# A change to a kernel

A Trainium2 kernel in Tile. Each change is traced through the code before it is run; then its result is given, and at the end why.

## The inputs

From the reference program:

~~~python
kernel_name = 'mk_recurrent_d1_jaxref_r8_4b7ec9'
def setup_inputs(seed: int=0):
    np.random.seed(seed)
    _w = jnp.asarray
    def _L0_attn_setup():
        import jax, jax.numpy as jnp
        import numpy as np
        import math
        B, L, D, H = (32, 64, 512, 32)
        HD = D // H
        key = jax.random.key(seed)
        ks = jax.random.split(key, 9)
        s = 1.0 / math.sqrt(D)
        return {'x': jax.random.normal(ks[0], (B, L, D), jnp.float32), 'Wq': jax.random.normal(ks[1], (D, D), jnp.float32) * s, 'bq': jax.random.normal(ks[2], (D,), jnp.float32) * s, 'Wk': jax.random.normal(ks[3], (D, D), jnp.float32) * s, 'bk': jax.random.normal(ks[4], (D,), jnp.float32) * s, 'Wv': jax.random.normal(ks[5], (D, D), jnp.float32) * s, 'bv': jax.random.normal(ks[6], (D,), jnp.float32) * s, 'Wo': jax.random.normal(ks[7], (D, D), jnp.float32) * s, 'bo': jax.random.normal(ks[8], (D,), jnp.float32) * s}
    _L0_attn_in = _L0_attn_setup()
    def _L0_ffn_setup():
        import jax, jax.numpy as jnp
        import numpy as np
        BATCH, TOK, DIM, OUT = (4, 256, 512, 512)
        E, R, TOP_K = (8, 16, 2)
        SCALING = 16.0 / R
        key = jax.random.key(seed)
        ks = jax.random.split(key, 6)
        return {'x': jax.random.normal(ks[0], (BATCH, TOK, DIM), dtype=jnp.float32), 'W_base': jax.random.normal(ks[1], (OUT, DIM), dtype=jnp.float32) / np.sqrt(DIM), 'b_base': jax.random.normal(ks[2], (OUT,), dtype=jnp.float32) * 0.01, 'W_gate': jax.random.normal(ks[3], (E, DIM), dtype=jnp.float32) * 0.01, 'A': jax.random.normal(ks[4], (E, R, DIM), dtype=jnp.float32) / np.sqrt(DIM), 'B': jax.random.normal(ks[5], (OUT, OUT // OUT * R * 0 + R), dtype=jnp.float32)[None].repeat(E, 0) * 0.0 + jax.random.normal(ks[5], (E, OUT, R), dtype=jnp.float32) * 0.02}
    _L0_ffn_in = _L0_ffn_setup()
    _d = {'L0_attn_x': _L0_attn_in['x'], 'L0_attn_Wq': _L0_attn_in['Wq'], 'L0_attn_bq': _L0_attn_in['bq'], 'L0_attn_Wk': _L0_attn_in['Wk'], 'L0_attn_bk': _L0_attn_in['bk'], 'L0_attn_Wv': _L0_attn_in['Wv'], 'L0_attn_bv': _L0_attn_in['bv'], 'L0_attn_Wo': _L0_attn_in['Wo'], 'L0_attn_bo': _L0_attn_in['bo'], 'L0_ffn_W_base': _L0_ffn_in['W_base'], 'L0_ffn_b_base': _L0_ffn_in['b_base'], 'L0_ffn_W_gate': _L0_ffn_in['W_gate'], 'L0_ffn_A': _L0_ffn_in['A'], 'L0_ffn_B': _L0_ffn_in['B']}
    _x0 = _d['L0_attn_x']
    _d['L0_attn_x'] = jax.random.normal(jax.random.fold_in(jax.random.key(seed), 1), (2, 1024, 512), dtype=_x0.dtype)
    del _x0
    return _d
~~~

## The kernel

This version passes the check below.

~~~python
from contextlib import ExitStack
import concourse.bass as bass
import concourse.tile as tile
from concourse import mybir
from concourse.masks import make_identity
from concourse._compat import with_exitstack
F32 = mybir.dt.float32
BF16 = mybir.dt.bfloat16
I32 = mybir.dt.int32
AF = mybir.ActivationFunctionType
ALU = mybir.AluOpType
AX = mybir.AxisListType
PSUM = bass.MemoryType.PSUM
PE = mybir.EngineType.PE
P = 128
D = 512
H = 32
HD = 16
HP = 32
VS = HD + 1
VW = H * VS + HP - VS
NG = H // 4
KC = D // P
E = 8
R = 16
ER = E * R
LN_EPS = 1e-5
NEG = -3.0e38
Z_LOW, Z_HIGH = 1.0e-20, 1.0e20
@with_exitstack
def attn_gated_block(ctx: ExitStack, tc: tile.TileContext, *args):
    nc = tc.nc
    flag = ctx.enter_context(tc.tile_pool(name="flag", bufs=1))
    sound = flag.tile([1, 1], I32, name="sound")
    with ExitStack() as direct_ctx:
        direct(direct_ctx, tc, sound, *args)
    n = nc.values_load(sound[0:1, 0:1])
    with tc.If(n < P):
        with ExitStack() as general_ctx:
            general(general_ctx, tc, *args)
def direct(ctx, tc, sound, x, wq, wk, wv, wo, wb, wa, wg, wB, bq, bk, bv, bo, bb, out):
    nc = tc.nc
    NB, L, _ = x.shape
    C = 512
    NC = L // C
    TT = C // P
    cst = ctx.enter_context(tc.tile_pool(name="cst", bufs=1))
    sb = ctx.enter_context(tc.tile_pool(name="sb", bufs=2))
    small = ctx.enter_context(tc.tile_pool(name="small", bufs=3))
    ps_s = ctx.enter_context(tc.tile_pool(name="ps_s", bufs=2, space=PSUM))
    ps_mm = ctx.enter_context(tc.tile_pool(name="ps_mm", bufs=2, space=PSUM))
    ps_av = ctx.enter_context(tc.tile_pool(name="ps_av", bufs=2, space=PSUM))
    def load_x(b, i, tag):
        xt = sb.tile([P, D], F32, tag=tag, bufs=4 if tag == "x" else 2, name=f"{tag}_{b}_{i}")
        nc.sync.dma_start(out=xt, in_=x[b, i * P : (i + 1) * P, :])
        return xt
    first = [load_x(0, i, "x") for i in range(TT)]
    def load_w(src, cols, name, eng, o0=0):
        t = cst.tile([P, KC, cols], F32, name=name)
        eng.dma_start(
            out=t, in_=src.rearrange("(kc p) o -> p kc o", p=P)[:, :, o0 : o0 + cols]
        )
        return t
    def load_b(src, name):
        t = cst.tile([P, D], F32, name=name)
        nc.sync.dma_start(out=t, in_=src.partition_broadcast(P))
        return t
    def load_bT(src, name):
        t = cst.tile([P, KC], F32, name=name)
        nc.scalar.dma_start(out=t, in_=src.rearrange("(kc p) -> p kc", p=P))
        return t
    bq_sb = load_bT(bq, "bq_sb")
    bk_sb = load_bT(bk, "bk_sb")
    wq_sb, wk_sb = [], []
    for oc in range(KC):
        wq_sb.append(load_w(wq, P, f"wq_sb{oc}", nc.scalar if oc == 0 else nc.sync, oc * P))
        wk_sb.append(load_w(wk, P, f"wk_sb{oc}", nc.scalar if oc == 0 else nc.sync, oc * P))
        if oc == 0:
            wv_sb = load_w(wv, D, "wv_sb", nc.sync)
            bv_sb = load_b(bv, "bv_sb")
    wag_sb = cst.tile([P, KC, ER + E], F32, name="wag_sb")
    nc.sync.dma_start(out=wag_sb[:, :, 0:ER], in_=wa.rearrange("(kc p) o -> p kc o", p=P))
    nc.sync.dma_start(out=wag_sb[:, :, ER:], in_=wg.rearrange("(kc p) o -> p kc o", p=P))
    wb_sb = load_w(wb, D, "wb_sb", nc.sync)
    wB_sb = cst.tile([P, D], F32, name="wB_sb")
    nc.sync.dma_start(out=wB_sb, in_=wB)
    bb_sb = load_b(bb, "bb_sb")
    wo_sb = load_w(wo, D, "wo_sb", nc.sync)
    bo_sb = load_b(bo, "bo_sb")
    ident = cst.tile([P, P], F32, name="ident")
    make_identity(nc, ident)
    mhalf = cst.tile([P, 1], F32, name="mhalf")
    nc.gpsimd.memset(mhalf, -0.5)
    half = cst.tile([P, 2], F32, name="half")
    for par in range(2):
        nc.vector.tensor_reduce(
            half[:, par : par + 1],
            ident.rearrange("p (s a d) -> p a s d", a=2, d=HD)[:, par],
            AX.XY,
            ALU.add,
        )
    causal = cst.tile([P, P], F32, name="causal")
    nc.gpsimd.memset(causal, 1.0)
    nc.gpsimd.affine_select(
        out=causal, in_=causal, compare_op=ALU.is_ge, fill=0.0, base=0,
        pattern=[[1, P]], channel_multiplier=-1,
    )
    rev = cst.tile([P, E], F32, name="rev")
    nc.gpsimd.iota(
        rev, pattern=[[-1, E]], base=E, channel_multiplier=0,
        allow_small_or_imprecise_dtypes=True,
    )
    ones = cst.tile([P, 1], F32, name="ones")
    nc.gpsimd.memset(ones, 1.0)
    n_groups = NB * KC * NC * 2
    rc_all = cst.tile([P, n_groups, TT, 4], F32, name="rc_all")
    MM = 0.853
    TR = 0.06
    xns, xnTs, kTs, qTs, vs, gs, otoks = {}, {}, {}, {}, {}, {}, {}
    def mm_tile(name):
        return ps_mm.tile([P, D], F32, tag="mm", name=name)
    def norm_task(b, c):
        for t in range(TT):
            i = c * TT + t
            xt = first[t] if (b, c) == (0, 0) else load_x(b, i, "x")
            st = small.tile([P, 6], F32, tag="st", name="st")
            nc.vector.bn_stats(out=st, in_=xt)
            mv = small.tile([P, 2], F32, tag="mv", name="mv")
            nc.vector.bn_aggr(out=mv, in_=st)
            ve = small.tile([P, 1], F32, tag="ve", name="ve")
            nc.vector.tensor_scalar(ve, mv[:, 1:2], LN_EPS, None, ALU.add)
            rstd = small.tile([P, 1], F32, tag="rstd", name="rstd")
            nc.gpsimd.tensor_tensor(rstd, ve, mhalf, ALU.pow)
            nc.vector.tensor_scalar(xt, xt, mv[:, 0:1], rstd, ALU.subtract, ALU.mult)
            xns[b, i] = xt
        yield 0.0
    def turn_task(b, c):
        xnT = sb.tile([P, KC, C], F32, tag="xnT", bufs=3, name=f"xnT_{b}_{c}")
        xnTs[b, c] = xnT
        for t in range(TT):
            xn = xns.pop((b, c * TT + t))
            pt = mm_tile("pt_x")
            for k in range(KC):
                nc.tensor.transpose(pt[:, k * P : (k + 1) * P], xn[:, k * P : (k + 1) * P], ident)
            nc.scalar.copy(
                xnT[:, :, t * P : (t + 1) * P], pt.rearrange("p (k t) -> p k t", k=KC)
            )
            yield 4 * TR
    def qk_task(b, oc, c):
        xnT = xnTs[b, c]
        pq = mm_tile("pq")
        for k in range(KC):
            nc.tensor.matmul(
                pq, lhsT=wq_sb[oc][:, k, :], rhs=xnT[:, k, :], start=k == 0, stop=k == KC - 1
            )
            if k < KC - 1:
                yield MM
        qT = sb.tile([P, 2, C], F32, tag="qT", bufs=3, name=f"qT_{b}_{oc}_{c}")
        for par in range(2):
            nc.vector.tensor_scalar(
                qT[:, par], pq, bq_sb[:, oc : oc + 1], half[:, par : par + 1], ALU.add, ALU.mult
            )
        qTs[b, oc, c] = qT
        yield MM
        pk = mm_tile("pk")
        for k in range(KC):
            nc.tensor.matmul(
                pk, lhsT=wk_sb[oc][:, k, :], rhs=xnT[:, k, :], start=k == 0, stop=k == KC - 1
            )
            if k < KC - 1:
                yield MM
        kT = sb.tile([P, C], F32, tag="kT", bufs=4, name=f"kT_{b}_{oc}_{c}")
        nc.vector.tensor_scalar(kT, pk, bk_sb[:, oc : oc + 1], None, ALU.add)
        kTs[b, oc, c] = kT
        yield MM
    def project(ps, b, i, w, stop=True):
        xnT, t = xnTs[b, i // TT], i % TT
        for k in range(KC):
            nc.tensor.matmul(
                ps,
                lhsT=xnT[:, k, t * P : (t + 1) * P],
                rhs=w[:, k, :],
                start=k == 0,
                stop=stop and k == KC - 1,
            )
            if k < KC - 1:
                yield
    def v_task(b, i):
        pv = mm_tile("pv")
        for _ in project(pv, b, i, wv_sb):
            yield MM
        v = sb.tile([P, VW], F32, tag="v", bufs=12, name=f"v_{b}_{i}")
        vh = v[:, 0 : H * VS].rearrange("p (h r) -> p h r", h=H)
        nc.gpsimd.memset(vh[:, :, HD : HD + 1], 1.0)
        nc.gpsimd.memset(v[:, H * VS : VW], 0.0)
        nc.vector.tensor_add(
            vh[:, :, 0:HD],
            pv.rearrange("p (h r) -> p h r", h=H),
            bv_sb.rearrange("p (h r) -> p h r", h=H),
        )
        vs[b, i] = v
        yield MM
    def routed(hl):
        lg = hl[:, :, ER : ER + E]
        def each(name):
            return small.tile([P, TT], F32, tag=name, bufs=1, name=name)
        def every(name):
            return small.tile([P, TT, E], F32, tag=name, bufs=1, name=name)
        def over(t):
            return t.unsqueeze(2).to_broadcast([P, TT, E])
        mx = each("mx")
        nc.vector.tensor_reduce(mx, lg, AX.X, ALU.max)
        pr = every("pr")
        nc.vector.tensor_tensor(pr, lg, over(mx), ALU.subtract)
        nc.scalar.activation(pr, pr, AF.Exp)
        z = each("z")
        nc.vector.tensor_reduce(z, pr, AX.X, ALU.add)
        nc.vector.reciprocal(z, z)
        nc.vector.tensor_tensor(pr, pr, over(z), ALU.mult)
        def top(p, n):
            m = each(f"m{n}")
            nc.vector.tensor_reduce(m, p, AX.X, ALU.max)
            key = every(f"key{n}")
            nc.vector.tensor_tensor(key, p, over(m), ALU.is_equal)
            nc.vector.tensor_tensor(
                key, key, rev.unsqueeze(1).to_broadcast([P, TT, E]), ALU.mult
            )
            k = each(f"k{n}")
            nc.vector.tensor_reduce(k, key, AX.X, ALU.max)
            nc.vector.tensor_tensor(key, key, over(k), ALU.is_equal)
            nc.vector.tensor_tensor(key, key, over(m), ALU.mult)
            return m, key
        m1, r1 = top(pr, 1)
        nc.vector.tensor_tensor(pr, pr, r1, ALU.subtract)
        m2, r2 = top(pr, 2)
        nc.vector.tensor_add(m1, m1, m2)
        nc.vector.reciprocal(m1, m1)
        nc.vector.tensor_add(r1, r1, r2)
        nc.vector.tensor_tensor(r1, r1, over(m1), ALU.mult)
        hw = sb.tile([P, TT, ER], F32, tag="hw", bufs=1, name="hw")
        nc.vector.tensor_tensor(
            hw.rearrange("p t (e r) -> p t e r", e=E),
            hl[:, :, 0:ER].rearrange("p t (e r) -> p t e r", e=E),
            r1.unsqueeze(3).to_broadcast([P, TT, E, R]),
            ALU.mult,
        )
        return hw
    hws, hwTs, routed_at, now = {}, {}, {}, [0]
    def route_task(b, c):
        hl = sb.tile([P, TT, ER + E], F32, tag="hl", bufs=1, name="hl")
        for t in range(TT):
            ph = mm_tile("ph")[:, 0 : ER + E]
            for _ in project(ph, b, c * TT + t, wag_sb):
                yield MM * (ER + E) / D
            nc.scalar.copy(hl[:, t], ph)
            yield MM * (ER + E) / D
        hws[b, c] = routed(hl)
        routed_at[b, c] = now[0]
    def route_turn_task(b, c):
        pt = mm_tile("pt_h")
        hw = hws.pop((b, c))
        for t in range(TT):
            nc.tensor.transpose(pt[:, t * P : t * P + P], hw[:, t], ident)
        hwTs[b, c] = sb.tile([P, TT, P], F32, tag="hwT", bufs=2, name="hwT")
        nc.scalar.copy(hwTs[b, c].rearrange("p t k -> p (t k)"), pt)
        yield 4 * TR
    def gate_task(b, i):
        pb = mm_tile("pb")
        for _ in project(pb, b, i, wb_sb, stop=False):
            yield MM
        yield MM
        nc.tensor.matmul(
            pb, lhsT=hwTs[b, i // TT][:, i % TT], rhs=wB_sb, start=False, stop=True
        )
        gt = sb.tile([P, D], F32, tag="g", bufs=8, name=f"g_{b}_{i}")
        nc.vector.tensor_add(gt, pb, bb_sb)
        sg = sb.tile([P, D], F32, tag="tmp", name="sg")
        nc.scalar.activation(sg, gt, AF.Tanh, scale=0.5)
        nc.gpsimd.tensor_scalar(sg, sg, 0.5, 0.5, ALU.mult, ALU.add)
        nc.gpsimd.tensor_tensor(gt, gt, sg, ALU.mult)
        gs[b, i] = gt
        yield MM
    def post_task(b, oc, c, par, avs):
        if (b, c) not in otoks:
            otoks[b, c] = sb.tile([P, TT, D], F32, tag="otok", name=f"otok_{b}_{c}")
        pt4 = mm_tile("pt_o").rearrange("p (t h r) -> p t h r", t=TT, h=4)
        for t in range(TT):
            nc.tensor.transpose(
                pt4[:, t].rearrange("p h r -> p (h r)"), avs[:, t * P : t * P + P], ident
            )
        rc = rc_all[:, ((b * KC + oc) * NC + c) * 2 + par]
        nc.vector.reciprocal(rc, pt4[:, :, :, HD])
        heads = otoks[b, c].rearrange("p t (o s a d) -> p t o s a d", o=KC, s=4, a=2)
        nc.vector.tensor_tensor(
            heads[:, :, oc, :, par, :],
            pt4[:, :, :, 0:HD],
            rc.unsqueeze(3).to_broadcast([P, TT, 4, HD]),
            ALU.mult,
        )
        yield 4 * TR
    def turned(otok, t, k0, k1):
        pt = mm_tile("pt_y")
        for k in range(k0, k1):
            nc.tensor.transpose(pt[:, k * P : k * P + P], otok[:, t, k * P : k * P + P], ident)
        oT = sb.tile([P, KC, P], F32, tag="oT", name="oT")
        nc.scalar.copy(
            oT[:, k0:k1].rearrange("p k t -> p (k t)"), pt[:, k0 * P : k1 * P]
        )
        return oT
    def out_task(b, c):
        oTs, xs = {}, {}
        for t in range(TT + 1):
            if t < TT:
                oTs[t] = turned(otoks[b, c], t, 0, KC)
                xs[t] = load_x(b, c * TT + t, "xr")
                yield 4 * TR
            if t > 0:
                i = c * TT + t - 1
                oT = oTs.pop(t - 1)
                po = mm_tile("po")
                for k in range(KC):
                    nc.tensor.matmul(
                        po, lhsT=oT[:, k, :], rhs=wo_sb[:, k, :], start=k == 0, stop=k == KC - 1
                    )
                    if k < KC - 1:
                        yield MM
                xt = xs.pop(t - 1)
                y = sb.tile([P, D], F32, tag="tmp", name="y")
                nc.vector.tensor_add(y, po, bo_sb)
                nc.gpsimd.tensor_tensor(y, y, gs.pop((b, i)), ALU.mult)
                nc.gpsimd.tensor_tensor(y, y, xt, ALU.add)
                nc.sync.dma_start(out=out[b, i * P : (i + 1) * P, :], in_=y)
                yield MM
    bases = {}
    def most_task(b, c):
        oTs = {}
        for t in range(TT + 1):
            i = c * TT + t
            if t < TT:
                oTs[t] = turned(otoks[b, c], t, 0, KC - 1)
                bases[i] = load_x(b, i, "x")
                yield 3 * TR
            if t > 0:
                oT = oTs.pop(t - 1)
                po = mm_tile("po")
                for k in range(KC - 1):
                    nc.tensor.matmul(
                        po, lhsT=oT[:, k, :], rhs=wo_sb[:, k, :], start=k == 0, stop=k == KC - 2
                    )
                    if k < KC - 2:
                        yield MM
                y = sb.tile([P, D], F32, tag="tmp", name="y")
                nc.vector.tensor_add(y, po, bo_sb)
                nc.gpsimd.tensor_tensor(y, y, gs[b, i - 1], ALU.mult)
                nc.gpsimd.tensor_tensor(bases[i - 1], bases[i - 1], y, ALU.add)
                yield MM
    def rest_task(b, c):
        oTs = {}
        for t in range(TT + 1):
            if t < TT:
                oTs[t] = turned(otoks[b, c], t, KC - 1, KC)
                yield TR
            if t > 0:
                i = c * TT + t - 1
                po = mm_tile("po")
                nc.tensor.matmul(
                    po, lhsT=oTs.pop(t - 1)[:, KC - 1], rhs=wo_sb[:, KC - 1], start=True, stop=True
                )
                y = sb.tile([P, D], F32, tag="tmp", name="y")
                nc.vector.tensor_tensor(y, po, gs.pop((b, i)), ALU.mult)
                nc.vector.tensor_tensor(y, y, bases[i], ALU.add)
                nc.sync.dma_start(out=out[b, i * P : (i + 1) * P, :], in_=y)
                yield MM
    def in_range(g0, g1):
        flat = rc_all[:, g0:g1].rearrange("p g t h -> p (g t h)")
        low = sb.tile([P, D], F32, tag="tmp", name="low")[:, 0 : (g1 - g0) * TT * 4]
        nc.vector.tensor_scalar(low, flat, 1.0 / Z_HIGH, None, ALU.is_ge)
        nc.vector.scalar_tensor_tensor(low, flat, 1.0 / Z_LOW, low, ALU.is_le, ALU.mult)
        return low
    first_fine = small.tile([P, 1], F32, tag="first_fine", bufs=1, name="first_fine")
    def test_task():
        nc.vector.tensor_reduce(first_fine, in_range(0, n_groups - 2), AX.X, ALU.min)
        yield 0.0
    def unit_steps(c):
        k0 = c * TT
        steps = []
        for par in range(2):
            steps += [[(par, kt, 0, C, 0)] for kt in range(k0 + 1)]
            steps.append([(par, k0 + 1, P, C - P, 0), (par, k0 + 3, C - P, P, C - P)])
        steps.append([(par, k0 + 2, 2 * P, 2 * P, 2 * P * par) for par in range(2)])
        return steps
    units = [(b, oc, c) for b in range(NB) for oc in range(KC) for c in range(NC)]
    plan, starts = [], {}
    for u in units:
        starts[u] = len(plan)
        steps = unit_steps(u[2])
        plan += [(u, s, n == 0, n == len(steps) - 1) for n, s in enumerate(steps)]
    tasks = []
    for b in range(NB):
        for c in range(NC):
            s0 = starts[b, 0, c]
            tasks.append((s0 - 9, -9, norm_task(b, c), 0.0))
            tasks.append((s0 - 2, -9, turn_task(b, c), 16 * TR))
            for oc in range(KC):
                u = units.index((b, oc, c))
                after = starts[units[u - 2]] if u > 2 else -9
                tasks.append((starts[b, oc, c] - 1, after, qk_task(b, oc, c), 8 * MM))
            for t in range(TT):
                use = s0 + 4 * c + (1, 2, 5 + 4 * c, 2)[t]
                after = starts[b, 0, 0] + 2 if b and c else -9
                tasks.append((use, after, v_task(b, c * TT + t), 4 * MM))
            done = starts[b, KC - 1, c] + len(unit_steps(c))
            tasks.append((done - 16, -9, route_task(b, c), TT * KC * MM * (ER + E) / D))
            tasks.append(
                (done - 12, lambda n, u=(b, c): n > routed_at.get(u, n) + 1, route_turn_task(b, c), 4 * TR)
            )
            for t in range(TT):
                ready = lambda n, u=(b, c): u in hwTs
                tasks.append((done - 11 + 2 * t, ready, gate_task(b, c * TT + t), 5 * MM))
            if (b, c) != (NB - 1, NC - 1):
                late = min(len(plan) - 1, done + 14)
                tasks.append((late, done + 2, out_task(b, c), 16 * (TR + MM)))
            else:
                before = starts[b, KC - 1, c] + 2
                tasks.append((len(plan) - 1, before, test_task(), 0.0))
                tasks.append((len(plan) - 1, before, most_task(b, c), 12 * (TR + MM)))
                tasks.append((len(plan) + 1, len(plan) + 1, rest_task(b, c), 4 * (TR + MM)))
    tasks.sort(key=lambda x: x[0])
    total = sum(x[3] for x in tasks if x[0] < len(plan))
    early = sum(x[3] for x in tasks if x[0] <= 0)
    spent = 0.0
    urgent, active = [], []
    def released(x, n):
        return x[1](n) if callable(x[1]) else x[1] <= n
    def fill(n):
        nonlocal spent
        now[0] = n
        while urgent and urgent[0][0] <= n:
            for _ in urgent.pop(0)[1]:
                pass
        share = early + (total - early) * (n + 1) / len(plan)
        while tasks:
            task = active[0] if active else next((x for x in tasks if released(x, n)), None)
            if task is None:
                return
            must = task[0] <= n + 1 or any(x[0] <= n + 1 for x in tasks)
            if not must and spent >= share:
                return
            active[:] = [task]
            try:
                cost = next(task[2])
            except StopIteration:
                tasks.remove(task)
                active.clear()
                continue
            spent += cost
    avs_now = {}
    def scores(n):
        (b, oc, c), pieces, _, _ = plan[n]
        ss = [ps_s.tile([P, 2, C], F32, tag="s", name=f"s{p}") for p in range(2)]
        for m, (par, kt, q0, w, col) in enumerate(pieces):
            kT = kTs[b, oc, kt // TT]
            for s in range(4):
                rows = slice(32 * s, 32 * s + 32)
                nc.tensor.matmul(
                    ss[s // 2][:, s % 2, col : col + w],
                    lhsT=kT[rows, kt % TT * P : kt % TT * P + P],
                    rhs=qTs[b, oc, c][rows, par, q0 : q0 + w],
                    start=m == 0,
                    stop=m == len(pieces) - 1,
                )
        pt = sb.tile([P, 4, C], F32, tag="pt", name="pt")
        for pair in range(2):
            nc.scalar.activation(pt[:, 2 * pair : 2 * pair + 2], ss[pair], AF.Exp, scale=0.25)
        cols = [col for _, kt, _, _, col in pieces if kt >= c * TT]
        if cols:
            gap = cols[-1] - cols[0]
            for pair in range(2):
                hs = slice(2 * pair, 2 * pair + 2)
                if gap:
                    d = pt[:, hs, 0 : 2 * gap] if 2 * gap <= C else pt[:, hs, :]
                    if gap == C // 2:
                        d = pt[:, hs].rearrange("p h (m q) -> p h m q", m=2)[:, :, :, 0:P]
                    else:
                        d = pt[:, hs].rearrange("p h (m q) -> p h m q", q=P)[:, :, 0::3, :]
                    mask = causal.unsqueeze(1).unsqueeze(1).to_broadcast([P, 2, 2, P])
                else:
                    d = pt[:, hs, 0:P]
                    mask = causal.unsqueeze(1).to_broadcast([P, 2, P])
                nc.vector.tensor_tensor(d, d, mask, ALU.mult)
        return pt
    def values(n, pt):
        (b, oc, c), pieces, is_first, is_last = plan[n]
        if is_first:
            avs_now.clear()
        for par, kt, q0, w, col in pieces:
            start = par not in avs_now
            if start:
                avs_now[par] = ps_av.tile([P, C], F32, tag="av", name=f"av{par}")
            for s in range(4):
                h = 8 * oc + 2 * s + par
                nc.tensor.matmul(
                    avs_now[par][32 * s : 32 * s + 32, q0 : q0 + w],
                    lhsT=vs[b, kt][:, h * VS : h * VS + HP],
                    rhs=pt[:, s, col : col + w],
                    start=start,
                    stop=is_last,
                )
        if is_last:
            for par in range(2):
                avs = sb.tile([P, C], F32, tag="avs", name="avs")
                nc.vector.tensor_copy(avs, avs_now[par])
                urgent.append((n + 2, post_task(b, oc, c, par, avs)))
    with tc.manual_schedule(engines={PE}):
        for task in [x for x in tasks if x[0] < 0]:
            for cost in task[2]:
                spent += cost
            tasks.remove(task)
        pts = {}
        for n in range(len(plan)):
            pts[n] = scores(n)
            if n > 0:
                values(n - 1, pts.pop(n - 1))
            fill(n)
        last = len(plan) - 1
        values(last, pts.pop(last))
        while urgent or tasks:
            fill(last + 99)
        last = in_range(n_groups - 2, n_groups)
        fine = small.tile([P, 1], F32, tag="fine", bufs=1, name="fine")
        nc.vector.tensor_reduce(fine, last, AX.X, ALU.min)
        nc.vector.tensor_tensor(fine, fine, first_fine, ALU.mult)
        pn = mm_tile("pn")
        nc.tensor.matmul(pn[0:1, 0:1], lhsT=fine, rhs=ones, start=True, stop=True)
        nc.vector.tensor_copy(sound, pn[0:1, 0:1])
def general(
    ctx,
    tc: tile.TileContext,
    x: bass.AP,
    wq: bass.AP,
    wk: bass.AP,
    wv: bass.AP,
    wo: bass.AP,
    wb: bass.AP,
    wa: bass.AP,
    wg: bass.AP,
    wB: bass.AP,
    bq: bass.AP,
    bk: bass.AP,
    bv: bass.AP,
    bo: bass.AP,
    bb: bass.AP,
    out: bass.AP,
):
    nc = tc.nc
    NB, L, _ = x.shape
    NCH = L // 256
    cst = ctx.enter_context(tc.tile_pool(name="cst", bufs=1))
    sb = ctx.enter_context(tc.tile_pool(name="sb", bufs=2))
    small = ctx.enter_context(tc.tile_pool(name="small", bufs=3))
    ps_s = ctx.enter_context(tc.tile_pool(name="ps_s", bufs=2, space=PSUM))
    ps_mm = ctx.enter_context(tc.tile_pool(name="ps_mm", bufs=2, space=PSUM))
    ps_tr = ctx.enter_context(tc.tile_pool(name="ps_tr", bufs=1, space=PSUM))
    ps_av = ctx.enter_context(tc.tile_pool(name="ps_av", bufs=1, space=PSUM))
    def load_x(b, i):
        xt = sb.tile([P, D], F32, tag="x", bufs=5, name=f"x_{b}_{i}")
        nc.sync.dma_start(out=xt, in_=x[b, i * P : (i + 1) * P, :])
        return xt
    xs = {(0, 0): load_x(0, 0), (0, 1): load_x(0, 1)}
    def load_w(src, cols, name, eng):
        t = cst.tile([P, KC, cols], F32, name=name)
        eng.dma_start(out=t, in_=src.rearrange("(kc p) o -> p kc o", p=P))
        return t
    def load_b(src, name):
        t = cst.tile([P, D], F32, name=name)
        nc.scalar.dma_start(out=t, in_=src.partition_broadcast(P))
        return t
    wag_sb = cst.tile([P, KC, ER + E], F32, name="wag_sb")
    nc.scalar.dma_start(out=wag_sb[:, :, 0:ER], in_=wa.rearrange("(kc p) o -> p kc o", p=P))
    nc.scalar.dma_start(out=wag_sb[:, :, ER:], in_=wg.rearrange("(kc p) o -> p kc o", p=P))
    wq_sb = load_w(wq, D, "wq_sb", nc.sync)
    bq_sb = load_b(bq, "bq_sb")
    wk_sb = load_w(wk, D, "wk_sb", nc.scalar)
    bk_sb = load_b(bk, "bk_sb")
    wv_sb = load_w(wv, D, "wv_sb", nc.sync)
    bv_sb = load_b(bv, "bv_sb")
    wb_sb = load_w(wb, D, "wb_sb", nc.scalar)
    wB_sb = cst.tile([P, D], F32, name="wB_sb")
    nc.sync.dma_start(out=wB_sb, in_=wB)
    bb_sb = load_b(bb, "bb_sb")
    wo_sb = load_w(wo, D, "wo_sb", nc.sync)
    bo_sb = load_b(bo, "bo_sb")
    ident = cst.tile([P, P], F32, name="ident")
    make_identity(nc, ident)
    ident16 = cst.tile([P, P], BF16, name="ident16")
    nc.vector.tensor_copy(ident16, ident)
    mask16 = cst.tile([P, P], BF16, name="mask16")
    nc.gpsimd.memset(mask16, 0.0)
    nc.gpsimd.affine_select(
        out=mask16, in_=mask16, compare_op=ALU.is_ge, fill=NEG, base=0,
        pattern=[[-1, P]], channel_multiplier=1,
    )
    maskT16 = cst.tile([P, P], BF16, name="maskT16")
    nc.gpsimd.memset(maskT16, 0.0)
    nc.gpsimd.affine_select(
        out=maskT16, in_=maskT16, compare_op=ALU.is_ge, fill=NEG, base=0,
        pattern=[[1, P]], channel_multiplier=-1,
    )
    rev = cst.tile([P, E], F32, name="rev")
    nc.gpsimd.iota(
        rev, pattern=[[-1, E]], base=E, channel_multiplier=0,
        allow_small_or_imprecise_dtypes=True,
    )
    mhalf = cst.tile([P, 1], F32, name="mhalf")
    nc.gpsimd.memset(mhalf, -0.5)
    qtoks, ktoks = [], []
    for n in range(2):
        qt = cst.tile([P, H, HP], F32, name=f"qtok{n}")
        nc.gpsimd.memset(qt, 0.0)
        qtoks.append(qt)
        kt = cst.tile([P, H, HP], F32, name=f"ktok{n}")
        nc.gpsimd.memset(kt, 0.0)
        nc.gpsimd.memset(kt[:, :, HD : HD + 1], 1.0)
        ktoks.append(kt)
    def layernorm_T(b, i):
        xt = xs[b, i]
        st = small.tile([P, 6], F32, tag="st", name="st")
        nc.vector.bn_stats(out=st, in_=xt)
        mv = small.tile([P, 2], F32, tag="mv", name="mv")
        nc.vector.bn_aggr(out=mv, in_=st)
        ve = small.tile([P, 1], F32, tag="ve", name="ve")
        nc.vector.tensor_scalar(ve, mv[:, 1:2], LN_EPS, None, ALU.add)
        rstd = small.tile([P, 1], F32, tag="rstd", name="rstd")
        nc.gpsimd.tensor_tensor(rstd, ve, mhalf, ALU.pow)
        xn = sb.tile([P, D], F32, tag="xn", bufs=1, name="xn")
        nc.vector.tensor_scalar(xn, xt, mv[:, 0:1], rstd, ALU.subtract, ALU.mult)
        pt = ps_tr.tile([P, D], F32, tag="tr", name="pt_x")
        for k in range(KC):
            nc.tensor.transpose(pt[:, k * P : (k + 1) * P], xn[:, k * P : (k + 1) * P], ident)
        xnT = sb.tile([P, KC, P], F32, tag="xnT", name="xnT")
        nc.scalar.copy(xnT.rearrange("p k t -> p (k t)"), pt)
        return xnT
    def project(ps, xnT, w, stop=True):
        for k in range(KC):
            nc.tensor.matmul(
                ps, lhsT=xnT[:, k, :], rhs=w[:, k, :], start=(k == 0), stop=stop and k == KC - 1
            )
    def routed(xnT):
        ph = ps_mm.tile([P, D], F32, tag="mm", name="ph")
        project(ph[:, 0 : ER + E], xnT, wag_sb)
        nmx = small.tile([P, 1], F32, tag="nmx", name="nmx")
        nc.vector.tensor_reduce(nmx, ph[:, ER : ER + E], AX.X, ALU.max, negate=True)
        ex = small.tile([P, E], F32, tag="ex", name="ex")
        z = small.tile([P, 1], F32, tag="z", name="z")
        nc.scalar.activation(ex, ph[:, ER : ER + E], AF.Exp, bias=nmx, accum_out=z)
        rz = small.tile([P, 1], F32, tag="rz", name="rz")
        nc.vector.reciprocal(rz, z)
        pr = small.tile([P, E], F32, tag="pr", name="pr")
        nc.vector.tensor_scalar(pr, ex, rz, None, ALU.mult)
        def top(p, n):
            m = small.tile([P, 1], F32, tag=f"m{n}", name=f"m{n}")
            nc.vector.tensor_reduce(m, p, AX.X, ALU.max)
            key = small.tile([P, E], F32, tag=f"key{n}", name=f"key{n}")
            nc.vector.scalar_tensor_tensor(key, p, m, rev, ALU.is_equal, ALU.mult)
            k = small.tile([P, 1], F32, tag=f"k{n}", name=f"k{n}")
            nc.vector.tensor_reduce(k, key, AX.X, ALU.max)
            r = small.tile([P, E], F32, tag=f"r{n}", name=f"r{n}")
            nc.vector.tensor_scalar(r, key, k, m, ALU.is_equal, ALU.mult)
            return m, r
        m1, r1 = top(pr, 1)
        pr2 = small.tile([P, E], F32, tag="pr2", name="pr2")
        nc.vector.tensor_sub(pr2, pr, r1)
        m2, r2 = top(pr2, 2)
        sm = small.tile([P, 1], F32, tag="sm", name="sm")
        nc.vector.tensor_add(sm, m1, m2)
        rs = small.tile([P, 1], F32, tag="rs", name="rs")
        nc.vector.reciprocal(rs, sm)
        rw = small.tile([P, E], F32, tag="rw", name="rw")
        nc.vector.tensor_add(rw, r1, r2)
        rwn = small.tile([P, E], F32, tag="rwn", name="rwn")
        nc.vector.tensor_scalar(rwn, rw, rs, None, ALU.mult)
        hw = sb.tile([P, E, R], F32, tag="hw", name="hw")
        nc.vector.tensor_tensor(
            hw,
            ph[:, 0:ER].rearrange("p (e r) -> p e r", e=E),
            rwn.unsqueeze(2).to_broadcast([P, E, R]),
            ALU.mult,
        )
        pt = ps_tr.tile([P, D], F32, tag="tr", name="pt_h")
        nc.tensor.transpose(pt[:, 0:P], hw.rearrange("p e r -> p (e r)"), ident)
        hwT = sb.tile([P, P], F32, tag="hwT", name="hwT")
        nc.scalar.copy(hwT, pt[:, 0:P])
        return hwT
    def transposed_heads(tok, dst, cols):
        for half in range(2):
            pt = ps_tr.tile([P, D], F32, tag="tr", name="pt_q")
            for n in range(4):
                g = 4 * half + n
                nc.tensor.transpose(
                    pt[:, n * P : (n + 1) * P],
                    tok[:, 4 * g : 4 * g + 4, :].rearrange("p h r -> p (h r)"),
                    ident,
                )
            nc.scalar.copy(
                dst[:, 4 * half : 4 * half + 4, cols], pt.rearrange("p (g t) -> p g t", g=4)
            )
    batch = {}
    def front(b, c):
        if c == 0:
            batch[b] = {"kT": [], "v": []}
        kTs, vs = batch[b]["kT"], batch[b]["v"]
        for i in (2 * c, 2 * c + 1):
            if (b, i) not in xs:
                xs[b, i] = load_x(b, i)
        kT = sb.tile([P, NG, 256], F32, tag="kT", bufs=5, name=f"kT_{b}_{c}")
        kTs.append(kT)
        qT = sb.tile([P, NG, 256], F32, tag="qT", name=f"qT_{b}_{c}")
        gs = []
        for i in (2 * c, 2 * c + 1):
            cols = slice((i % 2) * P, (i % 2) * P + P)
            qtok, ktok = qtoks[i % 2], ktoks[i % 2]
            xnT = layernorm_T(b, i)
            yield
            pq = ps_mm.tile([P, D], F32, tag="mm", name="pq")
            project(pq, xnT, wq_sb)
            nc.vector.tensor_add(
                qtok[:, :, 0:HD],
                pq.rearrange("p (h r) -> p h r", h=H),
                bq_sb.rearrange("p (h r) -> p h r", h=H),
            )
            pk = ps_mm.tile([P, D], F32, tag="mm", name="pk")
            project(pk, xnT, wk_sb)
            nc.vector.tensor_add(
                ktok[:, :, 0:HD],
                pk.rearrange("p (h r) -> p h r", h=H),
                bk_sb.rearrange("p (h r) -> p h r", h=H),
            )
            transposed_heads(qtok, qT, cols)
            transposed_heads(ktok, kT, cols)
            yield
            nu = (i + 4) // 4
            if nu > 1:
                mx0 = sb.tile([P, H], F32, tag="mx0", name="mx0")
            for g in range(NG):
                for u in range(nu):
                    last = u == nu - 1
                    n = (i + 1 - 4 * u) * P if last else 512
                    ss = [ps_s.tile([P, 2, 512], F32, tag="s", name=f"s1{p}") for p in range(2)]
                    for k0 in range(0, n, 256):
                        k1 = min(n, k0 + 256)
                        for j in range(4):
                            rows = slice(32 * j, 32 * j + HD)
                            nc.tensor.matmul(
                                ss[j // 2][:, j % 2, k0:k1],
                                lhsT=qT[rows, g, cols],
                                rhs=kTs[2 * u + k0 // 256][rows, g, 0 : k1 - k0],
                                start=True,
                                stop=not (last and k1 == n),
                            )
                    if last:
                        for j in range(4):
                            nc.tensor.matmul(
                                ss[j // 2][:, j % 2, n - P : n], lhsT=ident16, rhs=mask16,
                                start=False, stop=True,
                            )
                    for pair in range(2):
                        hs = slice(4 * g + 2 * pair, 4 * g + 2 * pair + 2)
                        if not last:
                            dst = mx0[:, hs]
                        elif nu == 1:
                            dst = qtok[:, hs, HD]
                        else:
                            dst = small.tile([P, 2], F32, tag="mx1", name="mx1")
                        nc.vector.tensor_reduce(
                            dst, ss[pair][:, :, 0:n], AX.X, ALU.max, negate=True
                        )
                        if last and nu > 1:
                            nc.vector.tensor_tensor(qtok[:, hs, HD], mx0[:, hs], dst, ALU.min)
                if g == 1:
                    pv = ps_mm.tile([P, D], F32, tag="mm", name="pv")
                    project(pv, xnT, wv_sb)
                    v = sb.tile([P, VW], F32, tag="v", bufs=10, name=f"v_{b}_{i}")
                    vs.append(v)
                    vh = v[:, 0 : H * VS].rearrange("p (h r) -> p h r", h=H)
                    nc.gpsimd.memset(vh[:, :, HD : HD + 1], 1.0)
                    nc.gpsimd.memset(v[:, H * VS : VW], 0.0)
                    nc.vector.tensor_add(
                        vh[:, :, 0:HD],
                        pv.rearrange("p (h r) -> p h r", h=H),
                        bv_sb.rearrange("p (h r) -> p h r", h=H),
                    )
                elif g == 3:
                    hwT = routed(xnT)
                elif g == 5:
                    pb = ps_mm.tile([P, D], F32, tag="mm", name="pb")
                    project(pb, xnT, wb_sb, stop=False)
                    nc.tensor.matmul(pb, lhsT=hwT, rhs=wB_sb, start=False, stop=True)
                    gt = sb.tile([P, D], F32, tag="g", bufs=4, name=f"g_{b}_{i}")
                    nc.vector.tensor_add(gt, pb, bb_sb)
                    eg = sb.tile([P, D], F32, tag="tmp", name="eg")
                    nc.gpsimd.tensor_scalar(eg, gt, -87.0, None, ALU.max)
                    nc.scalar.activation(eg, eg, AF.Exp, scale=-1.0)
                    nc.gpsimd.tensor_scalar(eg, eg, 1.0, None, ALU.add)
                    nc.vector.reciprocal(eg, eg)
                    nc.gpsimd.tensor_tensor(gt, gt, eg, ALU.mult)
                    gs.append(gt)
                yield
            transposed_heads(qtok, qT, cols)
            yield
        return qT, gs
    def back(b, c, qT, gs, step):
        kTs, vs = batch[b]["kT"], batch[b]["v"]
        otok = sb.tile([P, 2, D], F32, tag="otok", bufs=1, name="otok")
        for g in range(NG):
            av = ps_av.tile([P, 256], F32, tag="av", name="av")
            for t in range(c + 1):
                n = 384 if t == c else 512
                ss = [ps_s.tile([P, 2, 512], F32, tag="s", name=f"s2{p}") for p in range(2)]
                for half in range(2):
                    q0 = P if t == c and half else 0
                    for j in range(4):
                        rows = slice(32 * j, 32 * j + HD + 1)
                        nc.tensor.matmul(
                            ss[j // 2][:, j % 2, half * 256 : half * 256 + 256 - q0],
                            lhsT=kTs[t][rows, g, half * P : half * P + P],
                            rhs=qT[rows, g, q0:256],
                            start=half == 0,
                            stop=half == 1 and t < c,
                        )
                if t == c:
                    for j in range(4):
                        s = ss[j // 2].rearrange("p h (b q) -> p h b q", b=2)
                        nc.tensor.matmul(
                            s[:, j % 2, :, 0:P],
                            lhsT=ident16,
                            rhs=maskT16.unsqueeze(1).to_broadcast([P, 2, P]),
                            start=False,
                            stop=True,
                        )
                pts = []
                for pair in range(2):
                    pt = sb.tile([P, 2, 512], F32, tag="pt", bufs=4, name="pt")
                    nc.scalar.activation(pt[:, :, 0:n], ss[pair][:, :, 0:n], AF.Exp, scale=0.25)
                    pts.append(pt)
                for half in range(2):
                    q0 = P if t == c and half else 0
                    for j in range(4):
                        h = 4 * g + j
                        nc.tensor.matmul(
                            av[32 * j : 32 * j + 32, q0:256],
                            lhsT=vs[2 * t + half][:, h * VS : h * VS + HP],
                            rhs=pts[j // 2][:, j % 2, half * 256 : half * 256 + 256 - q0],
                            start=(t == 0 and half == 0),
                            stop=(t == c and half == 1),
                        )
            avs = sb.tile([P, 256], F32, tag="avs", name="avs")
            nc.vector.tensor_copy(avs, av)
            pt4 = ps_tr.tile([P, 2, 4, HP], F32, tag="tr", name="pt_o")
            for t in range(2):
                nc.tensor.transpose(
                    pt4[:, t].rearrange("p h r -> p (h r)"), avs[:, t * P : t * P + P], ident
                )
            rc = small.tile([P, 2, 4], F32, tag="rc", name="rc")
            nc.vector.reciprocal(rc, pt4[:, :, :, HD])
            nc.vector.tensor_tensor(
                otok[:, :, 64 * g : 64 * g + 64].rearrange("p t (h r) -> p t h r", h=4),
                pt4[:, :, :, 0:HD],
                rc.unsqueeze(3).to_broadcast([P, 2, 4, HD]),
                ALU.mult,
            )
            step()
        for t in range(2):
            i = 2 * c + t
            pt = ps_tr.tile([P, D], F32, tag="tr", name="pt_y")
            for k in range(KC):
                nc.tensor.transpose(
                    pt[:, k * P : k * P + P], otok[:, t, k * P : k * P + P], ident
                )
            oT = sb.tile([P, KC, P], F32, tag="oT", name="oT")
            nc.scalar.copy(oT.rearrange("p k t -> p (k t)"), pt)
            po = ps_mm.tile([P, D], F32, tag="mm", name="po")
            project(po, oT, wo_sb)
            y = sb.tile([P, D], F32, tag="tmp", name="y")
            nc.vector.tensor_add(y, po, bo_sb)
            nc.gpsimd.tensor_tensor(y, y, gs[t], ALU.mult)
            nc.gpsimd.tensor_tensor(y, y, xs[b, i], ALU.add)
            nc.sync.dma_start(out=out[b, i * P : (i + 1) * P, :], in_=y)
    class Front:
        def __init__(self, b, c):
            self.gen, self.said = front(b, c), None
        def step(self, n=1):
            for _ in range(n):
                if self.said is None:
                    try:
                        next(self.gen)
                    except StopIteration as e:
                        self.said = e.value
        def rest(self):
            while self.said is None:
                self.step()
            return self.said
    chunks = [(b, c) for b in range(NB) for c in range(NCH)]
    cur = Front(*chunks[0])
    for n, (b, c) in enumerate(chunks):
        qT, gs = cur.rest()
        nxt = Front(*chunks[n + 1]) if n + 1 < len(chunks) else None
        back(b, c, qT, gs, (lambda: nxt.step(3)) if nxt else (lambda: None))
        cur = nxt
_OUT = (2, 1024, 512)
def kernel(**inputs):
    import numpy as _np
    import concourse.bacc as _bacc
    import concourse.tile as _tile
    from concourse import mybir as _mybir
    from concourse.bass_utils import run_bass_kernel_spmd as _run
    i = {k: _np.asarray(v) for k, v in inputs.items()}
    D_, ER_ = 512, 128
    laid = {
        "x": i["L0_attn_x"],
        "wq": i["L0_attn_Wq"].T,
        "wk": i["L0_attn_Wk"].T,
        "wv": i["L0_attn_Wv"].T,
        "wo": i["L0_attn_Wo"].T,
        "wb": i["L0_ffn_W_base"].T,
        "wa": i["L0_ffn_A"].reshape(ER_, D_).T,
        "wg": i["L0_ffn_W_gate"].T,
        "wB": i["L0_ffn_B"].transpose(0, 2, 1).reshape(ER_, D_),
        "bq": i["L0_attn_bq"],
        "bk": i["L0_attn_bk"],
        "bv": i["L0_attn_bv"],
        "bo": i["L0_attn_bo"],
        "bb": i["L0_ffn_b_base"],
    }
    nc = _bacc.Bacc("TRN2", target_bir_lowering=False, num_devices=1)
    arrays, args = {}, []
    for name, a in laid.items():
        a = _np.ascontiguousarray(a)
        arrays[f"in_{name}_dram"] = a
        args.append(
            nc.dram_tensor(
                f"in_{name}_dram", a.shape, _mybir.dt.from_np(a.dtype), kind="ExternalInput"
            ).ap()
        )
    args.append(nc.dram_tensor("out_0_dram", _OUT, _mybir.dt.float32, kind="ExternalOutput").ap())
    with _tile.TileContext(nc) as tc:
        attn_gated_block(tc, *args)
    r = _run(nc, [arrays], core_ids=[0])
    return r.results[0]["out_0_dram"]
~~~

## The check

Each version is built for the chip and then run in the instruction-level simulator with its race detector on. The run must end, and the outputs must be finite and agree with the reference within bounds. A version can fail by a data race, a semaphore race, a deadlock, NaN or inf, wrong values, a read of memory that it has not written, or a refusal by the build. The simulator fills memory that was never written with NaN and refuses most reads of bytes that still belong to an earlier tile. Tile gives a tile its slot at its first write; tiles of one tag take their slots in the order in which the code first writes them, while other ready work may be reordered; a deadlock over slots is found when the kernel is built.

## Change 1, to the kernel above

~~~diff
--- before.py
+++ after.py
@@ -418,7 +418,7 @@
                 ready = lambda n, u=(b, c): u in hwTs
                 tasks.append((done - 11 + 2 * t, ready, gate_task(b, c * TT + t), 5 * MM))
             if (b, c) != (NB - 1, NC - 1):
-                late = min(len(plan) - 1, done + 14)
+                late = min(len(plan) - 1, done + 17)
                 tasks.append((late, done + 2, out_task(b, c), 16 * (TR + MM)))
             else:
                 before = starts[b, KC - 1, c] + 2
@@ -427,7 +427,6 @@
                 tasks.append((len(plan) + 1, len(plan) + 1, rest_task(b, c), 4 * (TR + MM)))
     tasks.sort(key=lambda x: x[0])
     total = sum(x[3] for x in tasks if x[0] < len(plan))
-    early = sum(x[3] for x in tasks if x[0] <= 0)
     spent = 0.0
     urgent, active = [], []
     def released(x, n):
@@ -438,7 +437,7 @@
         while urgent and urgent[0][0] <= n:
             for _ in urgent.pop(0)[1]:
                 pass
-        share = early + (total - early) * (n + 1) / len(plan)
+        share = spent + (total - spent) / max(1, len(plan) - n)
         while tasks:
             task = active[0] if active else next((x for x in tasks if released(x, n)), None)
             if task is None:
~~~

### Trace

1. The diff, by hunk.
   - `late` goes from `done + 14` to `done + 17`. It moves the deadline of `out_task`, which reads `otoks` (tag "otok", 2 slots) and `gs` (tag "g", 8 slots) and writes `y` (tag "tmp", 2 slots).
   - `early` is deleted.
   - `share` becomes `spent + (total - spent) / max(1, len(plan) - n)`. It decides where every filler task falls in the PE's fixed order, and so touches every tag those tasks use.

2. Names and sizes. `early` was read only in the old `share`, so its removal leaves nothing undefined. `unit_steps(0)` has 5 steps and `unit_steps(1)` has 13, so `len(plan)` = 144. For b=0 the starts are 0, 5, 18, 23, 36, 41, 54, 59; for b=1 they are 72 higher. `done` is 59, 72, 131, 144.

3. Does the later deadline overrun "otok"? `out_task(0,0)` goes from 73 to 76, so it is forced by fill(75). `otok_1_0` is first written by the post of a unit ending at 76, urgent at 78. `out_task(0,1)` goes to 89, forced by fill(88), against 91. `out_task(1,0)` stays at 143. This closes on `must = task[0] <= n + 1`.

4. The pace. A chunk costs 62.83 without output; `total` is 4 × 62.83 + 3 × 14.61 + 10.96 = 306.1. The old share was an absolute line of about 2.07 per step, so overshoot was paid back by waiting. The new share is relative to `spent`: with a slope between 1.71 and 2.56, every fill takes three MM items (2.56). How far ahead does that run?

5. First trips. Before the loop `spent` = 7.78. The forced `v_task`, `turn_task` and `qk_task` bring it to 29.2 after fill(4). Fills 5 to 14 then run v4, v5, v7, qk(0,1,0), v6 and most of qk(0,1,1). Route(0,0) and route(0,1) have release -9 and end at n=17 and n=19. At n=22 spent is 70.6, the slope is 235.5/122 = 1.93, and route_turn(0,0) runs.

6. Middle trips. Gates(0,0) end at n=31, where route_turn(0,1) follows; gates(0,1) and the last two b=0 `qk_task`s end by n=43. All b=0 work except output is then issued, with spent = 125.7. The old line would stand near 99. At n=44 the norms of b=1 and turn(1,0) run; v(1,0) takes n=44 to 49, using the four spare "v" slots of 12. At n=50 turn(1,1) reuses the xnT slot of (0,0), whose readers are already issued: closed.

7. With both `out_task`s of b=0 unreleased (61 and 74), fill takes route(1,0), finished at n=52, and route(1,1), finished at n=54. Then qk(1,0,0), released at 54, runs to about n=57. The next released entry is route_turn(1,0), since `n > routed_at + 1` gives 57 > 53. It sets `hwTs[1, 0]`, so `ready` holds, and gate_task(1,0) starts at n=57, ending by n=59. No deadline at or below 60 remains to alter this, and qk(1,0,1) and `out_task(0,0)` are still held until 59 and 61. A one-item rounding at n=54 does not change the order.

8. Does that gate have a slot? `gt = sb.tile(... tag="g", bufs=8 ...)`: g_0_0 to g_0_7 hold all eight. They are freed only after `gs.pop((b, i))` is used in `out_task(0, ...)`, issued at n=61 or later. So `nc.vector.tensor_add(gt, pb, bb_sb)` for g_1_0 must wait for the multiply by g_0_0 in `out_task(0,0)`.

9. Can `out_task(0,0)` go ahead meanwhile? The waiting gate's `pb` holds one of two "mm" banks; the other might still serve qk and `po`. But the gate's `sg` has tag "tmp", and its first write, `nc.scalar.activation(sg, gt, AF.Tanh, ...)`, needs `gt`. The `y` of `out_task(0,0)` is a later tile of that tag, so its first write comes after `sg`'s. The cycle is: gt(1,0) waits for g_0_0; g_0_0 is freed after `y` is multiplied; `y` waits behind `sg`; `sg` waits for gt(1,0). Reordering on ScalarE, VectorE or GpSimd cannot break it, because tag order is fixed, as is the PE's order.

10. Other places: hw and hl, one slot each. hw(1,0) waits for route_turn(0,1), issued at n=31, and hw(1,1) for route_turn(1,0), issued before its own route turn. hwT(1,0) reuses the slot of gates already issued. These close. The arithmetic and operands are unchanged, so no value fault arises first.

11. Weighing. The otok deadline is harmless. The relative share lets a ninth "g" tile be ordered before the first of the eight can be released, and the shared "tmp" tag closes the ring on every schedule. The forecast is a deadlock over slots, found when the kernel is built.

Verdict before the run: it deadlocks (chance of passing: 5 in 100).

### Result

The version deadlocked.

~~~text
DeadlockException: Deadlock detected!
Tile v_1_4_2655 (needed by I-2656, InstMemset from kernel.py::194) is waiting for a slot of tag 'v' of pool 'sb' (bufs=12); all of that tag's slots are held by v_0_0_279, v_0_1_308, v_0_2_428, v_0_3_317, v_0_4_487, v_0_5_509, v_0_6_620, v_0_7_531, v_1_0_1680, v_1_1_1725, v_1_2_1808, v_1_3_1748.
Tile xr_0_2_2299 (needed by I-2300, InstDMACopy from kernel.py::55) is waiting for a slot of tag 'xr' of pool 'sb' (bufs=2); all of that tag's slots are held by xr_0_0_2237, xr_0_1_2246.
Tile g_1_0_2155 (needed by I-2156, InstTensorTensor from kernel.py::276) is waiting for a slot of tag 'g' of pool 'sb' (bufs=8); all of that tag's slots are held by g_0_0_1009, g_0_1_1124, g_0_2_1153, g_0_3_1192, g_0_4_1239, g_0_5_1293, g_0_6_1372, g_0_7_1516.
Tile pt_o_2178 (needed by I-2179, InstMatmult from kernel.py::288) is waiting for a slot of tag 'mm' of pool 'ps_mm' (bufs=2); all of that tag's slots are held by pb_2105, pq_2161.
If the tiles on a line above must be live at the same time, raise bufs= for their tag or give some of them another tag.
  line 944, in kernel: with _tile.TileContext(nc) as tc:
~~~

## Trying a fix

Steps 8 and 9 found it: g_1_0 waits while g_0_0 to g_0_7 hold all 8 "g" slots, and pb_2105 keeps an "mm" bank. Gates must start only when `gs` leaves a slot; raising bufs by four tiles (8 KiB per partition) would not fit in SBUF.

~~~diff
--- before.py
+++ after.py
@@ -416,5 +416,5 @@
             )
             for t in range(TT):
-                ready = lambda n, u=(b, c): u in hwTs
+                ready = lambda n, u=(b, c): u in hwTs and len(gs) < 8
                 tasks.append((done - 11 + 2 * t, ready, gate_task(b, c * TT + t), 5 * MM))
             if (b, c) != (NB - 1, NC - 1):
~~~

`gs` gains an entry per finished gate and loses one per output tile, and a started task stays active, so a gate now starts after the multiply that frees its slot. Gates of b=1 follow out_task(0,0), forced by fill(75), then out_task(0,1), forced by fill(88), well before deadlines 120 and 133. The seven earlier gates never block the eighth. The remaining risk is another slot cycle in the faster order; the hw, hwT, v and otok orders appear to close. Chance of passing: 88 in 100.

The patched version passed the check.

The run confirms that holding gates until `len(gs) < 8` closes the deadlock; the patched version was not run on a chip. The patch cures the fault: a ninth gate always needs an earlier multiply. It gives up the gates of b=1 as filler until an output task has run. The literal 8 must track `bufs=8`.

## Why change 1 failed

The rule follows from the code and the message: on an engine of fixed order, a task must not be ordered ahead of the one that frees its slot when the engine can stall on something that the waiting task holds. Here the gate's `pb_2105` keeps an "mm" bank until `g_1_0` has a slot, `pq_2161` has the other bank with its accumulation unfinished, and the PE stops at `pt_o_2178`, ahead of the output task that would free `g_0_0`. The old absolute line kept the output task ahead of the gate. By the code's arithmetic it stood near 128 at n = 57, while the gate of (1,0) needs about 155 spent, so the output task, with the earlier due, came first.

On a chip. The build stops while the instructions are being ordered, so no program exists and nothing reaches a chip.

The trace in hindsight. Step 8 decided it, and step 7's times fit the message: the gate near n = 57, then `pq_2161` from 59, `pt_o_2178` at 60.

Step 6 errs in "At n=44 the norms of b=1": norm(1,0) is due at 63 with release -9, ahead of the (0,1) gates due at 65 and 67, so it runs before those. The same step puts turn(1,1) at n=50, after all of v(1,0). It is due at 75, ahead of `v_1_2` due at 77, so it runs before that task, at n=48 and 49, and v(1,0) ends at n=50. Nothing turns on either slip.

Step 9 left open that the other bank "might still serve qk and po". The message settles this: `pq_2161` holds it and `pt_o_2178` queues next. The "tmp" ring of steps 9 and 11 follows from tag order, but the message does not name it. The patched version removes its premise too, since no gate starts without a free "g" slot.

To carry over. When a change to a filler schedule's pacing lets tasks run earlier on an engine of fixed order, check for each tag with few slots that, where the engine can stall on something that the waiting task holds, the task freeing a slot is still ordered before the task taking it, and count the tiles live at the earliest release.
